# A change to a kernel

A Trainium2 kernel in raw Bass. Each change is traced through the code before it is run; then its result is given, and at the end why.

## The inputs

From the reference program:

~~~python
kernel_name = 'mk_xattn_ffn_d1_seqx_r4_4fec20'
~~~

The reference program's inputs, by name, type and shape:

~~~text
x: float32 [2, 1024, 256]
ctx_1024: float32 [2, 64, 256]
mask_BxS2_bk0: bool [2, 64]
L0_xattn_ln_x_w: float32 [256]
L0_xattn_ln_x_b: float32 [256]
L0_xattn_ln_l_w: float32 [256]
L0_xattn_ln_l_b: float32 [256]
L0_xattn_Wq: float32 [256, 512]
L0_xattn_Wkv: float32 [256, 1024]
L0_xattn_q_scale: float32 [64]
L0_xattn_k_scale: float32 [64]
L0_xattn_Wo: float32 [512, 256]
L0_xattn_ln_o_w: float32 [256]
L0_xattn_ln_o_b: float32 [256]
L0_ffn_router_w: float32 [256, 16]
L0_ffn_expert_bias: float32 [16]
L0_ffn_shared_w1: float32 [1, 256, 1024]
L0_ffn_shared_w2: float32 [1, 256, 1024]
L0_ffn_shared_w3: float32 [1, 1024, 256]
L0_ffn_routed_w1: float32 [16, 256, 256]
L0_ffn_routed_w2: float32 [16, 256, 256]
L0_ffn_routed_w3: float32 [16, 256, 256]
~~~

## The kernel

This version passes the check below. Parts that the changes do not touch are left out, as marked.

~~~python
from contextlib import ExitStack
import concourse.bass as bass
from concourse import mybir
F32 = mybir.dt.float32
F32R = mybir.dt.float32r
I32 = mybir.dt.int32
ACT = mybir.ActivationFunctionType
ALU = mybir.AluOpType
AX = mybir.AxisListType
B, S, D = 2, 1024, 256
M = 64
H, DH = 8, 64
INNER = H * DH
P = 128
DK = D // P
TQ = S // P
TK = TQ + 1
NT = B * TQ
BH = B * H
QC = 512
CH = S // QC
STEPS = CH * TK
SCALE = 8.0
LN_EPS, L2_EPS = 1e-5, 1e-12
MASKED = -1e30
E, HID = 16, 256
SH = 1024
SU = SH // P
GR = 512
NG = NT * P // GR
TOP = 2
NS = (TOP * NT * P + E * (P - 1)) // P
FAR = 99.0
KEYS = S + M
PIECES = [(0, 384), (384, 384), (768, KEYS - 768)]
NP_ = len(PIECES) * TQ
def wait(eng, sem, value):
    if isinstance(value, int) and value <= 0:
        return
    eng.wait_ge(sem, value)
def build(nc, x, ctx, mask, ln_x_w, ln_x_b, ln_l_w, ln_l_b, wq, wkv, q_scale, k_scale, wo,
          ln_o_w, ln_o_b, router_w, expert_bias, sw1, sw2, sw3, rw1, rw2, rw3, out, dbg=None):
    es = ExitStack()
    def sb(name, shape, dt=F32, stack=es):
        return stack.enter_context(nc.sbuf_tensor(name, shape, dt))
    def sem(name):
        return es.enter_context(nc.semaphore(name))
    xs_dram = nc.dram_tensor("slot_rows", (NS * P, D), F32, kind="Internal").ap()
    ys_dram = nc.dram_tensor("slot_results", (NS * P, D), F32, kind="Internal").ap()
    ident = sb("ident", [P, P])
# ... lines 51 to 55 left out
    qks = sb("qks", [P, 2])
# ... lines 57 to 69 left out
    first = ExitStack()
# ... lines 71 to 95 left out
    cst.enter_context(nc.sbuf_tensor("rest_of_first", [P, (nc.sbuf_bytes_remaining - first_end) // 4], F32))
    att = ExitStack()
    on = sb("on", [P, TQ, BH, DH], stack=att)
    kn = sb("kn", [P, BH, TK, DH], stack=att)
    vn = sb("vn", [P, BH, TK, DH + 1], stack=att)
    dup = sb("dup", [P, TQ + TK, 2, DH], stack=att)
    qT1 = [sb(f"q_hi_lo{i}", [P, S], F32R, att) for i in range(2)]
    qT2 = [sb(f"q_hi_max{i}", [P, S], F32R, att) for i in range(2)]
    kT1 = [sb(f"k_hi_hi{i}", [P, TK * P], F32R, att) for i in range(2)]
    kT2 = [sb(f"k_lo_one{i}", [P, TK * P], F32R, att) for i in range(2)]
    prob = sb("prob", [P, 3, QC], stack=att)
    mx = sb("mx", [P, TQ, len(PIECES)], stack=att)
    mbias = [sb(f"mbias{i}", [P, 1], stack=att) for i in range(2)]
    mm = sb("mm", [P, TQ], stack=att)
    zneg = sb("zneg", [P, TQ, DH + 1], stack=att)
    rec = sb("rec", [P, 2, QC // P], stack=att)
    maskrow = sb("maskrow", [P, BH, M], stack=att)
    firstrow = sb("firstrow", [P, P], stack=att)
# ... lines 114 to 126 left out
    rt.enter_context(nc.sbuf_tensor("below_routing", [P, (B * H * TQ * DH) + 3 * NT * D], F32))
# ... lines 128 to 148 left out
    OVER_D = -(-rt_bytes // (4 * DK * 2 * HID))
    rt.close()
    cst.close()
    bank = [es.enter_context(nc.psum_tensor(f"bank{i}", [P, 512], F32)) for i in range(8)]
# ... lines 153 to 157 left out
    q_made, k_made, v_made = sem("q_made"), sem("k_made"), sem("v_made")
    sq_ready, ssq_ready, nrm_ready = sem("sq_ready"), sem("ssq_ready"), sem("nrm_ready")
    q_used, k_used, v_used = sem("q_used"), sem("k_used"), sem("v_used")
    dup_ready, heads_turned, scaled, split = sem("dup_ready"), sem("heads_turned"), sem("scaled"), sem("split")
    piece_made, piece_used = sem("piece_made"), sem("piece_used")
    neg_ready, neg_turned, neg_row = sem("neg_ready"), sem("neg_turned"), sem("neg_row")
    scores_made, probs_ready, pv_done = sem("scores_made"), sem("probs_ready"), sem("pv_done")
# ... lines 165 to 184 left out
    NC_CONST = 20
    def pair_loop(eng, body, n):
        body(0)
        with eng.Fori(1, n - 1) as t:
            body(t)
        body(n - 1)
    def head_loop(eng, body):
        body(0, 0, True)
        body(1, 1, True)
        with eng.Fori(1, BH // 2 - 1) as i:
            body(2 * i, 0, True)
            body(2 * i + 1, 1, True)
        body(BH - 2, 0, True)
        body(BH - 1, 1, False)
    def inside(s):
        return not isinstance(s, int) or 0 <= s < NS
    def slot_loop(eng, body):
        for c in range(4):
            body(c, 0, c)
        with eng.Fori(1, NS // 4) as i:
            for c in range(4):
                body(4 * i + c, i, c)
        for s in range(NS // 4 * 4, NS + 2):
            body(s, s // 4, s % 4)
    piece_steps, at = {}, 0
    for s in range(5, 16):
        n = 3 if s >= 14 else 2
        piece_steps[s] = range(at, at + n)
        at += n
    assert at == NP_
    TURNS = [("k", 0, 4), ("k", 4, 4), ("k", 8, 1), ("q", 0, 4), ("q", 4, 4)]
    NTURN = len(TURNS)
    TURN_BANK = [6, 7, 6, 7, 6]
    NEG_BANK = [7, 6]
    GB = NG - 1
    FIRST = 2
    COUNT_AT = 17
    def beside(n):
        t = FIRST + n // 2
        return t if n >= 0 and n % 2 == 0 and t < TQ else None
    def cbanks(t):
        i = 4 if t == 0 else 6
        return bank[i], bank[i + 1]
    block = es.enter_context(nc.Block())
    @block.sync
    def _(sp):
# ... lines 231 to 236 left out
        def load_x(t, kind):
            wait(sp, x_used, t)
            for b in range(B):
                if kind == "latent":
                    sp.dma_start(xin[:, b, :], x[b, bass.ds(t * P, P), :]).then_inc(x_loaded, 16)
                else:
                    for r in range(P // M):
                        sp.dma_start(xin[r * M:(r + 1) * M, b, :], ctx[b, :, :]).then_inc(x_loaded, 16)
        load_x(0, "latent")
        for k in range(DK):
            sp.dma_start(wqkv[:, k, 0:INNER], wq[k * P:(k + 1) * P, :]).then_inc(c, 16)
            sp.dma_start(wqkv[:, k, INNER:], wkv[k * P:(k + 1) * P, :]).then_inc(c, 16)
        for r in range(2):
            sp.dma_start(qks[r * DH:(r + 1) * DH, 0:1], q_scale.rearrange("(p a) -> p a", a=1)).then_inc(c, 16)
            sp.dma_start(qks[r * DH:(r + 1) * DH, 1:2], k_scale.rearrange("(p a) -> p a", a=1)).then_inc(c, 16)
        for b in range(B):
            sp.dma_start(mask_i[:, b:b + 1], mask[b, :].rearrange("(m a) -> m a", a=1)).then_inc(c, 16)
# ... lines 254 to 259 left out
        for s in range(NS):
            sp.dma_start(xs_dram[s * P:(s + 1) * P, :], zrow[:, :]).then_inc(xs_zeroed, 16)
        sp.wait_ge(q_used, NT)
        sp.wait_ge(k_used, NT + B)
        sp.wait_ge(v_used, NT + B)
        sp.dma_start(wo_sb[:, :, :], wo.rearrange("(k p) d -> p k d", p=P)).then_inc(c_loaded, 16)
        sp.dma_start(lno[:, 0, :], ln_o_w.rearrange("(a d) -> a d", a=1).to_broadcast([P, D])).then_inc(c_loaded, 16)
        sp.dma_start(lno[:, 1, :], ln_o_b.rearrange("(a d) -> a d", a=1).to_broadcast([P, D])).then_inc(c_loaded, 16)
        sp.dma_start(ebias[:, :], expert_bias.rearrange("(a d) -> a d", a=1).to_broadcast([P, E])).then_inc(c_loaded, 16)
        def load_res(t):
            wait(sp, xres_used, t - 1)
            for b in range(B):
                sp.dma_start(xres[:, t % 2, b, :], x[b, bass.ds(t * P, P), :]).then_inc(xres_loaded[t % 2], 16)
        load_res(0)
        load_res(1)
        sp.wait_ge(o_ready, CH * BH)
        sp.wait_ge(scaled, NTURN * BH)
        for w, src in enumerate((sw1, sw2)):
            sp.dma_start(w12s[:, :, w, :], src[0].rearrange("(k p) h -> p k h", p=P)).then_inc(ws_loaded, 16)
        sp.dma_start(w3s[:, :, :], sw3[0].rearrange("(u p) d -> p u d", p=P)).then_inc(ws_loaded, 16)
        for t in range(2, TQ):
            load_res(t)
        def load_w12(e):
            sp.dma_start(w12r[:, e, :, 0:HID], rw1[e].rearrange("(k p) h -> p k h", p=P)).then_inc(wr_loaded, 16)
            sp.dma_start(w12r[:, e, :, HID:], rw2[e].rearrange("(k p) h -> p k h", p=P)).then_inc(wr_loaded, 16)
# ... lines 285 to 293 left out
        def slot(s, i, c):
            if inside(s + 3):
                wait(sp, slot_turned, s)
                sp.dma_start(xsl[:, (c + 3) % 4, :], xs_dram[bass.ds((s + 3) * P, P), :])\
                    .then_inc(slot_loaded[(c + 3) % 4], 16)
            if inside(s - 2):
                sp.wait_ge(yo_ready, s - 1)
                sp.dma_start(ys_dram[bass.ds((s - 2) * P, P), :], yo[:, c % 2, :]).then_inc(yo_stored[c % 2], 16)
# ... lines 302 to 309 left out
    def _(pool):
# ... lines 311 to 316 left out
        g.memset(maskf[:, :], MASKED)
        g.memset(zero[:, :], 0.0)
        g.memset(zrow[:, :], 0.0)
        g.memset(zneg[:, :, :], 0.0)
        g.memset(vn[:, :, :, DH:DH + 1], 1.0)
        g.drain()
        for i in range(2):
            g.memset(qT2[i][DH:P, :].bitcast(F32), 0.0)
            g.memset(kT2[i][DH:P, :].bitcast(F32), 0.0)
        g.drain()
        g.affine_select(out=ident[:, :], in_=ident[:, :], compare_op=ALU.not_equal, fill=1.0,
                        base=0, pattern=[[-1, P]], channel_multiplier=1)
        g.drain()
        g.memset(firstrow[0:1, :], 1.0)
        g.drain()
        for i in range(2):
            last = g.memset(kT2[i][DH:DH + 1, :].bitcast(F32), 1.0)
        last.then_inc(consts_made, 1)
        g.drain().then_inc(zeros_made, 1)
        pool.wait_ge(consts_loaded, 16 * NC_CONST)
        for b in range(B):
            for h in range(H):
# ... lines 339 to 341 left out
                                ALU.add, ALU.mult)
        g.tensor_scalar(qks[:, 0:1], qks[:, 0:1], SCALE, None, ALU.mult)
        g.drain().then_inc(masks_made, 1)
        pool.wait_ge(q_used, NT)
        pool.wait_ge(k_used, NT + B)
        def duplicate(hh):
            wait(pool, heads_turned, NTURN * hh)
            kin = kn[:, hh, :, :].unsqueeze(2).to_broadcast([P, TK, 2, DH])
            qin = on[:, :, hh, :].unsqueeze(2).to_broadcast([P, TQ, 2, DH])
            g.tensor_copy(dup[:, TQ:, :, :], kin)
            g.tensor_copy(dup[:, 0:TQ, :, :], qin).then_inc(dup_ready, 1)
        duplicate(0)
        with pool.Fori(1, BH) as hh:
            duplicate(hh)
        pool.wait_ge(o_ready, CH * BH)
        g.memset(upper[:, :], 1.0)
        g.memset(allones[:, :], 1.0)
# ... lines 359 to 363 left out
        g.affine_select(out=upper[:, :], in_=upper[:, :], compare_op=ALU.is_gt, fill=0.0,
                        base=0, pattern=[[1, P]], channel_multiplier=-1)
        g.drain().then_inc(d_consts, 1)
        pool.wait_ge(c_loaded, 64)
        def add_bias(t):
            pool.wait_ge(xres_loaded[t % 2], 32 * (t // 2 + 1))
            g.tensor_tensor(xres[:, t % 2, :, :], xres[:, t % 2, :, :], lno[:, 1, :].unsqueeze(1).to_broadcast([P, 2, D]),
                            ALU.add).then_inc(xres_ready, 1)
        add_bias(0)
        add_bias(1)
        for t in range(TQ):
            for k in range(2):
                pool.wait_ge(cvar_ready, 2 * t + k + 1)
                g.tensor_scalar(sd[:, :, :], mv[:, :, 1:2], LN_EPS, None, ALU.add)
                g.drain()
                g.tensor_tensor(rs[:, :, :], sd[:, :, :], half[:, :, :], ALU.pow).then_inc(crs_ready, 1)
            if t + 2 < TQ:
                add_bias(t + 2)
        pool.wait_ge(routed, 1)
        pool.wait_ge(xs_zeroed, 16 * NS)
        for n in range(NT):
            for k in range(TOP):
# ... lines 386 to 396 left out
    def _(pe):
        mm_ = nc.tensor.matmul
        pe.wait_ge(consts_made, 1)
        def turn_x(t):
            pe.wait_ge(xnorm_ready, t + 1)
            for c in range(B):
                for k in range(DK):
                    last = nc.tensor.transpose(bank[c][:, k * P:(k + 1) * P], xn2[:, c, k * P:(k + 1) * P], ident[:, :])
                last.then_inc(xt_turned, 1)
        def project(n, c, j):
            made, used = ((q_made, q_used), (k_made, k_used), (v_made, v_used))[j]
            pe.wait_ge(xT_ready, n + 1)
            wait(pe, used, n - 1)
            for k in range(DK):
                last = mm_(bank[2 + 3 * c + j][:, :], xT[:, c, k, :], wqkv[:, k, j * INNER:(j + 1) * INNER],
                           start=(k == 0), stop=(k == DK - 1))
            last.then_inc(made, 1)
        turn_x(0)
        def stage_a(t):
            for j in range(3):
                project(2 * t, 0, j)
            for j in range(2):
                project(2 * t + 1, 1, j)
            turn_x(t + 1)
            project(2 * t + 1, 1, 2)
        pe.wait_ge(consts_loaded, 16 * NC_CONST)
        pair_loop(pe, stage_a, TQ)
        for c in range(B):
            for j in (1, 2):
                project(NT + c, c, j)
        pe.wait_ge(q_used, NT)
        pe.wait_ge(k_used, NT + B)
        pe.wait_ge(v_used, NT + B)
        pe.wait_ge(masks_made, 1)
        def turn_head(hh, g):
            what, first, n = TURNS[g]
            if g == 0:
                pe.wait_ge(dup_ready, hh + 1)
                wait(pe, neg_row, 2 * hh)
            elif g == 1:
                wait(pe, neg_row, 2 * hh - 1)
            else:
                pe.wait_ge(split, NTURN * hh + g - 1)
            first += TQ if what == "k" else 0
            for j in range(n):
                last = nc.tensor.transpose(bank[TURN_BANK[g]][:, j * P:(j + 1) * P],
                                           dup[:, first + j, :, :].rearrange("p a d -> p (a d)"), ident[:, :])
            last.then_inc(heads_turned, 1)
        def piece(hh, p, k):
            tile, c = divmod(k, len(PIECES))
            first, n = PIECES[c]
            if k == 0:
                pe.wait_ge(split, NTURN * hh + 4)
            if tile == TQ // 2 and c == 0:
                pe.wait_ge(split, NTURN * hh + 5)
            wait(pe, piece_used, NP_ * hh + k - 1)
            dst = bank[2 + k % 2]
            last = mm_(dst[:, 0:n], qT1[p][:, tile * P:(tile + 1) * P], kT1[p][:, first:first + n],
                       start=True, stop=(c < 2))
            if c == 2:
                last = mm_(dst[:, n - M:n], firstrow[:, :], maskrow[:, hh, :], start=False, stop=True)
            last.then_inc(piece_made, 1)
        def turn_neg(hh, p):
            pe.wait_ge(neg_ready, hh + 1)
            for z in range(2):
                pe.wait_ge(split, NTURN * hh + (4 if z == 0 else 5))
                for j in range(4):
                    last = nc.tensor.transpose(bank[NEG_BANK[z]][0:DH + 1, j * P:(j + 1) * P],
                                               zneg[:, 4 * z + j, :], ident[:, :])
                last.then_inc(neg_turned, 1)
        def score_tile(hh, p, s):
            c, kt = divmod(s, TK)
            if s == 0:
                pe.wait_ge(neg_row, 2 * hh + 1)
            if s == TK:
                pe.wait_ge(neg_row, 2 * hh + 2)
            if s >= 2:
                pe.wait_ge(probs_ready, STEPS * hh + s - 1)
            mm_(bank[s % 2][:, :], kT1[p][:, kt * P:(kt + 1) * P], qT1[p][:, c * QC:(c + 1) * QC],
                start=True, stop=False)
            mm_(bank[s % 2][:, :], kT2[p][:, kt * P:(kt + 1) * P], qT2[p][:, c * QC:(c + 1) * QC],
                start=False, stop=True).then_inc(scores_made, 1)
        def weigh(hh, s):
            c, kt = divmod(s, TK)
            pe.wait_ge(probs_ready, STEPS * hh + s + 1)
            if kt == 0:
                wait(pe, o_ready, CH * hh + c - 1)
            for j in range(QC // P):
                last = mm_(bank[4 + c][:, j * (DH + 1):(j + 1) * (DH + 1)], prob[:, s % 3, j * P:(j + 1) * P],
                           vn[:, hh, kt, :], start=(kt == 0 and j == 0), stop=(kt == TK - 1),
                           skip_group_check=True)
            last.then_inc(pv_done, 1)
        for g in range(NTURN):
            turn_head(0, g)
        for k in range(NP_):
            piece(0, 0, k)
        turn_neg(0, 0)
        def stage_b(hh, p, prepare):
            for s in range(STEPS):
                score_tile(hh, p, s)
                if prepare and s < NTURN:
                    turn_head(hh + 1, s)
                if prepare:
                    for k in piece_steps.get(s, ()):
                        piece(hh + 1, 1 - p, k)
                if s:
                    weigh(hh, s - 1)
            if prepare:
                turn_neg(hh + 1, 1 - p)
            weigh(hh, STEPS - 1)
        head_loop(pe, stage_b)
        pe.wait_ge(o_ready, CH * BH)
        pe.wait_ge(c_loaded, 64)
        def turn_o(t):
            for c, free in ((1, xf_moved), (0, logits_ready)):
                if t >= FIRST:
                    wait(pe, free, t)
                for j in range(4):
                    src = on[:, t, c * H + 2 * j:c * H + 2 * j + 2, :].rearrange("p a d -> p (a d)")
                    last = nc.tensor.transpose(cbanks(t)[c][:, j * P:(j + 1) * P], src, ident[:, :])
                last.then_inc(o_turned, 1)
        def project_o(t):
            pe.wait_ge(oT_ready, 2 * t + 2)
            for c in range(B):
                for j in range(4):
                    last = mm_(cbanks(t)[0][:, c * D:(c + 1) * D], oT[:, t % 2, c, j * P:(j + 1) * P], wo_sb[:, j, :],
                               start=(c == 0 and j == 0), stop=(j == 3), skip_group_check=True)
            last.then_inc(y_made, 1)
        def turn_xf(t):
            pe.wait_ge(xf_ready, t + 1)
            for c in range(B):
                for k in range(DK):
                    last = nc.tensor.transpose(cbanks(t)[1][:, (c * DK + k) * P:(c * DK + k + 1) * P],
                                               xf[:, 2 * t + c, k * P:(k + 1) * P], ident[:, :])
            last.then_inc(xf_turned, 1)
        def route(t):
            pe.wait_ge(xf_moved, t + 1)
            pe.wait_ge(y_used, t + 1)
            for c in range(B):
                n = 2 * t + c
                for k in range(DK):
                    last = mm_(cbanks(t)[0][:, c * E:(c + 1) * E], xfT[:, k, n * P:(n + 1) * P], wr[:, k, :],
                               start=(c == 0 and k == 0), stop=(k == DK - 1), skip_group_check=True)
            last.then_inc(logits_made, 1)
# ... lines 541 to 543 left out
        def count_tokens():
            pe.wait_ge(taken_ready, 1)
            pe.wait_ge(d_consts, 1)
            pe.wait_ge(logits_ready, TQ)
            mm_(bank[6][:, 0:E], upper[:, :], taken[:, :], start=True, stop=True)
            mm_(bank[7][:, 0:E], allones[:, :], taken[:, :], start=True, stop=True).then_inc(counts_made, 1)
        def hidden(g, u):
            n = SU * g + u
            wait(pe, hid_ready, n - 1)
            for w in range(2):
                for k in range(DK):
                    last = mm_(bank[2 * (u % 2) + w][:, :], w12s[:, k, w, u * P:(u + 1) * P],
                               xfT[:, k, bass.ds(g * GR, GR)], start=(k == 0), stop=(k == DK - 1))
            last.then_inc(hid_made, 1)
        def down(g, u):
            pe.wait_ge(hid_ready, SU * g + u + 1)
            if u == 0:
                wait(pe, ysh_added, g)
            for j in range(4):
                last = mm_(bank[4 + j // 2][:, (j % 2) * D:(j % 2 + 1) * D], gsh[:, u % 2, j * P:(j + 1) * P],
                           w3s[:, u, :], start=(u == 0 and j % 2 == 0), stop=(u == SU - 1), skip_group_check=True)
            if u == SU - 1:
                last.then_inc(ysh_made, 1)
# ... lines 567 to 590 left out
        def turn_slot(s, i, c):
            pe.wait_ge(slot_loaded[c % 4], 16 * (i + c // 4 + 1))
            for k in range(DK):
                last = nc.tensor.transpose(bank[c % 2][:, k * P:(k + 1) * P], xsl[:, c % 4, k * P:(k + 1) * P],
                                           ident[:, :])
            last.then_inc(slot_turned, 1)
        def slot_hidden(s, p):
            e = nc.tensor.value_load(exps[0:1, bass.ds(s, 1)], min_val=0, max_val=E - 1)
            pe.wait_ge(slotT_ready, s + 1)
            wait(pe, rg_ready, s - 1)
            for k in range(DK):
                last = mm_(bank[2 + p][:, :], xsT[:, p, k, :], w12r[:, e, k, :],
                           start=(k == 0), stop=(k == DK - 1))
            last.then_inc(rh_made, 1)
        def turn_hidden(s, p):
            pe.wait_ge(rg_ready, s + 1)
            for k in range(2):
                last = nc.tensor.transpose(bank[4 + p][:, k * P:(k + 1) * P], rg[:, p, k * P:(k + 1) * P], ident[:, :])
            last.then_inc(rg_turned, 1)
        def slot_down(s, p):
            e = nc.tensor.value_load(exps[0:1, bass.ds(s, 1)], min_val=0, max_val=E - 1)
            pe.wait_ge(rgT_ready, s + 1)
            wait(pe, yo_ready, s - 1)
            for k in range(2):
                last = mm_(bank[6 + p][:, 0:D], rgT[:, p, k * P:(k + 1) * P], w3r[:, e, k, :],
                           start=(k == 0), stop=(k == 1))
            last.then_inc(ry_made, 1)
        def slot(s, i, c):
            if inside(s):
                slot_hidden(s, c % 2)
            if inside(s + 1):
                turn_slot(s + 1, i, c + 1)
            if inside(s - 1):
                turn_hidden(s - 1, (c + 1) % 2)
            if inside(s - 2):
                slot_down(s - 2, c % 2)
# ... lines 627 to 632 left out
    def _(act):
        a = nc.scalar.activation
        act.wait_ge(eps_made, 1)
        def deviations(first):
            act.wait_ge(var_ready, first)
            a(sd[:, :, :], mv[:, :, 1:2], ACT.Sqrt, bias=eps[:, :]).then_inc(sd_ready, 1)
        def affine(n, c, kind):
            act.wait_ge(xt_turned, n + 1)
            wait(act, v_made, n - 1)
            for k in range(DK):
                last = a(xT[:, c, k, :], bank[c][:, k * P:(k + 1) * P], ACT.Identity,
                         scale=lnw[:, kind, 0, k:k + 1], bias=lnw[:, kind, 1, k:k + 1])
            last.then_inc(xT_ready, 1)
        def square(n, c, i):
            wait(act, ssq_ready, n)
            act.wait_ge((q_made, k_made)[i], n + 1)
            a(sq[:, i, :], bank[2 + 3 * c + i][:, :], ACT.Square).then_inc(sq_ready, 1)
        def keep_v(t, n, c):
            act.wait_ge(v_made, n + 1)
            a(vn[:, c * H:(c + 1) * H, t, 0:DH], bank[4 + 3 * c][:, :].rearrange("p (h d) -> p h d", d=DH),
              ACT.Copy).then_inc(v_used, 1)
        def norms(n):
            act.wait_ge(ssq_ready, n + 1)
            a(nrm[:, :], ssq[:, :], ACT.Sqrt).then_inc(nrm_ready, 1)
# ... lines 657 to 683 left out
        act.wait_ge(masks_made, 1)
        act.wait_ge(zeros_made, 1)
        act.wait_ge(k_used, NT + B)
        def scale_head(hh, p, g):
            what, first, n = TURNS[g]
            act.wait_ge(heads_turned, NTURN * hh + g + 1)
            cols = slice(first * P, (first + n) * P)
            src = bank[TURN_BANK[g]]
            if what == "k":
                a(kT1[p][:, cols], src[:, 0:n * P], ACT.Copy, scale=qks[:, 1:2]).then_inc(scaled, 1)
            else:
                a(qT1[p][:, cols], src[:, 0:n * P], ACT.Copy, scale=qks[:, 0:1])
                a(qT2[p][0:DH, cols], src[0:DH, 0:n * P], ACT.Copy, scale=qks[0:DH, 0:1]).then_inc(scaled, 1)
        def keep_neg(hh, p):
            for z in range(2):
                act.wait_ge(neg_turned, 2 * hh + z + 1)
                a(qT2[p][DH:DH + 1, z * QC:(z + 1) * QC], bank[NEG_BANK[z]][DH:DH + 1, :],
                  ACT.Copy).then_inc(neg_row, 1)
        def exponentials(hh, p, s):
            act.wait_ge(scores_made, STEPS * hh + s + 1)
            wait(act, pv_done, STEPS * hh + s - 2)
            bias = mbias[p][:, :] if s % TK == TK - 1 else zero[:, :]
            a(prob[:, s % 3, :], bank[s % 2][:, :], ACT.Exp, bias=bias).then_inc(probs_ready, 1)
        for g in range(NTURN):
            scale_head(0, 0, g)
        keep_neg(0, 0)
        def stage_b(hh, p, prepare):
            for s in range(STEPS):
                exponentials(hh, p, s)
                if prepare and s < NTURN:
                    scale_head(hh + 1, 1 - p, s)
            if prepare:
                keep_neg(hh + 1, 1 - p)
        head_loop(act, stage_b)
        def copy_oT(t):
            for i, c in enumerate((1, 0)):
                act.wait_ge(o_turned, 2 * t + i + 1)
                a(oT[:, t % 2, c, :], cbanks(t)[c][:, :], ACT.Copy).then_inc(oT_ready, 1)
        def copy_xfT(t):
            act.wait_ge(xf_turned, t + 1)
            src = cbanks(t)[1][:, :].rearrange("p (c k n) -> p k c n", c=B, k=DK)
            dst = xfT[:, :, 2 * t * P:(2 * t + 2) * P].rearrange("p k (c n) -> p k c n", c=B)
            a(dst, src, ACT.Copy).then_inc(xf_moved, 1)
        def copy_logits(t):
            act.wait_ge(logits_made, t + 1)
            a(logits[:, 2 * t:2 * t + 2, :], cbanks(t)[0][:, 0:2 * E].rearrange("p (c e) -> p c e", c=B),
              ACT.Copy).then_inc(logits_ready, 1)
        for step in (copy_oT, copy_xfT, copy_logits):
            for t in range(FIRST):
                step(t)
        def shared(g):
            for u in range(SU):
# ... lines 736 to 744 left out
                act.wait_ge(hid_made, n + 1)
                wait(act, hid_ready, n - 1)
                a(sil[:, u % 2, :], bank[2 * (u % 2)][:, :], ACT.Silu).then_inc(sil_ready, 1)
                if beside(n - 1) is not None:
# ... lines 749 to 751 left out
        def copy_slotT(s, p):
            act.wait_ge(slot_turned, s + 1)
            a(xsT[:, p, :, :], bank[p][:, 0:D].rearrange("p (k n) -> p k n", k=DK), ACT.Copy).then_inc(slotT_ready, 1)
        def slot_silu(s, p):
            act.wait_ge(rh_made, s + 1)
            wait(act, rg_ready, s - 1)
            a(sil[:, p, 0:HID], bank[2 + p][:, 0:HID], ACT.Silu).then_inc(rsil_ready, 1)
        def copy_result(s, p, before):
            act.wait_ge(ry_made, s + 1)
            wait(act, yo_stored[p], 16 * before)
            a(yo[:, p, :], bank[6 + p][:, 0:D], ACT.Copy).then_inc(yo_ready, 1)
        def slot(s, i, c):
            if inside(s):
                slot_silu(s, c % 2)
            if inside(s + 1):
                copy_slotT(s + 1, (c + 1) % 2)
            if inside(s - 2):
                copy_result(s - 2, c % 2, 2 * i + (c - 2) // 2)
# ... lines 770 to 774 left out
    def _(dve):
        v = nc.vector
        def moments(src, made):
            for c in range(B):
                v.bn_stats(st[:, c, :], src(c))
            v.drain()
            for c in range(B):
                last = v.bn_aggr(mv[:, c, :], st[:, c, :])
            last.then_inc(made, 1)
        def normalise(dst, src, done=None):
            v.reciprocal(rs[:, :, :], sd[:, :, :])
            v.drain()
            for c in range(B):
                last = v.tensor_scalar(dst(c), src(c), mv[:, c, 0:1], rs[:, c, :], ALU.subtract, ALU.mult)
            if done is not None:
                last.then_inc(done, 1)
            v.drain()
# ... lines 792 to 805 left out
        def l2norm(t, n, c, latent, sq_at):
            parts = ((0, q_used, on), (1, k_used, kn)) if latent else ((1, k_used, kn),)
            for j, (i, _, _) in enumerate(parts):
                dve.wait_ge(sq_ready, sq_at + j + 1)
                last = v.tensor_reduce(ssq[:, i * H:(i + 1) * H], sq[:, i, :].rearrange("p (h d) -> p h d", d=DH),
                                       AX.X, ALU.add)
            last.then_inc(ssq_ready, 1)
            dve.wait_ge(nrm_ready, n + 1)
            v.tensor_scalar(rnr[:, :], nrm[:, :], L2_EPS, None, ALU.max)
            v.drain()
            v.reciprocal(rnr[:, :], rnr[:, :])
            v.drain()
            for i, used, dst in parts:
                rows = dst[:, t, c * H:(c + 1) * H, :] if i == 0 else dst[:, c * H:(c + 1) * H, t, :]
                v.tensor_tensor(rows, bank[2 + 3 * c + i][:, :].rearrange("p (h d) -> p h d", d=DH),
                                rnr[:, i * H:(i + 1) * H].unsqueeze(2).to_broadcast([P, H, DH]),
                                ALU.mult).then_inc(used, 1)
            v.drain()
        norm_pair(0, 0)
        def stage_a(t):
            if not (isinstance(t, int) and t == 0):
                l2norm(t - 1, 2 * t - 1, 1, True, 2 * (2 * t - 1))
            norm_pair(t + 1, 1 if isinstance(t, int) and t == TQ - 1 else 0)
            l2norm(t, 2 * t, 0, True, 2 * (2 * t))
        pair_loop(dve, stage_a, TQ)
        l2norm(TQ - 1, NT - 1, 1, True, 2 * (NT - 1))
        for c in range(B):
            l2norm(TQ, NT + c, c, False, 2 * NT + c)
        dve.wait_ge(masks_made, 1)
        def split_head(hh, p, g):
            what, first, n = TURNS[g]
            cols = slice(first * P, (first + n) * P)
            src = bank[TURN_BANK[g]]
            dve.wait_ge(scaled, NTURN * hh + g + 1)
            if what == "k":
                v.scalar_tensor_tensor(kT2[p][0:DH, cols], src[0:DH, 0:n * P], qks[0:DH, 1:2], kT1[p][0:DH, cols],
                                       ALU.mult, ALU.subtract).then_inc(split, 1)
            else:
                v.scalar_tensor_tensor(qT1[p][DH:P, cols], src[DH:P, 0:n * P], qks[DH:P, 0:1], qT1[p][DH:P, cols],
                                       ALU.mult, ALU.subtract).then_inc(split, 1)
        def reduce_piece(hh, k):
            tile, c = divmod(k, len(PIECES))
            dve.wait_ge(piece_made, NP_ * hh + k + 1)
            v.tensor_reduce(mx[:, tile, c:c + 1], bank[2 + k % 2][:, 0:PIECES[c][1]], AX.X, ALU.max)\
                .then_inc(piece_used, 1)
        def negate(hh, p):
            v.tensor_scalar(mbias[p][:, :], maskf[:, bass.ds(hh, 1)], 0.0, None, ALU.add)
            v.drain()
            v.tensor_reduce(mm[:, :], mx[:, :, :], AX.X, ALU.max)
            v.drain()
            wait(dve, neg_turned, 2 * hh)
            v.tensor_scalar(zneg[:, :, DH], mm[:, :], -1.0, None, ALU.mult).then_inc(neg_ready, 1)
        def divide(hh, c):
            dve.wait_ge(pv_done, STEPS * hh + TK * (c + 1))
            sums = bank[4 + c][:, 0:4 * (DH + 1)].rearrange("p (j d) -> p j d", d=DH + 1)
            v.reciprocal(rec[:, c, :], sums[:, :, DH])
            v.drain()
            v.tensor_tensor(on[:, 4 * c:4 * c + 4, hh, :], sums[:, :, 0:DH],
                            rec[:, c, :].unsqueeze(2).to_broadcast([P, 4, DH]), ALU.mult).then_inc(o_ready, 1)
        for g in range(NTURN):
            split_head(0, 0, g)
        for k in range(NP_):
            reduce_piece(0, k)
        negate(0, 0)
        def stage_b(hh, p, prepare):
            for s in range(STEPS):
                if prepare and s < NTURN:
                    split_head(hh + 1, 1 - p, s)
                if prepare:
                    for k in piece_steps.get(s, ()):
                        reduce_piece(hh + 1, k)
                if s == TK:
                    divide(hh, 0)
            if prepare:
                negate(hh + 1, 1 - p)
            divide(hh, 1)
        head_loop(dve, stage_b)
        v.drain()
        dve.wait_ge(c_loaded, 64)
        def product(g, u):
            n = SU * g + u
            dve.wait_ge(sil_ready, n + 1)
            v.tensor_tensor(gsh[:, u % 2, :], sil[:, u % 2, :], bank[2 * (u % 2) + 1][:, :], ALU.mult).then_inc(hid_ready, 1)
        def add_shared(g):
            dve.wait_ge(ysh_made, g + 1)
            for j in range(2):
                rows = x2[:, 4 * g + 2 * j:4 * g + 2 * j + 2, :]
                last = v.tensor_tensor(rows, bank[4 + j][:, :].rearrange("p (c d) -> p c d", c=2), rows, ALU.add)
            last.then_inc(ysh_added, 1)
            v.drain()
        def stage_c(t):
            def variances(src):
                for c in range(B):
                    v.bn_stats(st[:, c, :], src(c))
                v.drain()
                for c in range(B):
                    last = v.bn_aggr(mv[:, c, :], st[:, c, :])
                last.then_inc(cvar_ready, 1)
                v.drain()
# ... lines 905 to 927 left out
        def shared_product():
            nonlocal hid
            product(hid // SU, hid % SU)
            hid += 1
            if hid % SU == 1 and hid > 1:
                add_shared(hid // SU - 1)
# ... lines 934 to 939 left out
        def over_tiles(ap):
            return ap.unsqueeze(1).to_broadcast([P, NT, E])
        def over_experts(ap):
            return ap.unsqueeze(2).to_broadcast([P, NT, E])
# ... lines 944 to 970 left out
        src, step = 1, 1
# ... lines 972 to 976 left out
        before = work[src]
# ... lines 978 to 989 left out
        src, step = 0, 1
# ... lines 991 to 1026 left out
        def slot_product(s, p):
            dve.wait_ge(rsil_ready, s + 1)
            wait(dve, rg_turned, s - 1)
            v.tensor_tensor(rg[:, p, :], sil[:, p, 0:HID], bank[2 + p][:, HID:], ALU.mult).then_inc(rg_ready, 1)
        def copy_hidT(s, p):
            dve.wait_ge(rg_turned, s + 1)
            wait(dve, ry_made, s - 1)
            v.tensor_copy(rgT[:, p, :], bank[4 + p][:, 0:HID]).then_inc(rgT_ready, 1)
        def slot(s, i, c):
            if inside(s - 1):
                copy_hidT(s - 1, (c + 1) % 2)
            if inside(s):
                slot_product(s, c % 2)
        slot_loop(dve, slot)
        def combine(n):
            dve.wait_ge(gathered[n % 4], 32 * (n // 4 + 1))
            for k in range(TOP):
                last = v.scalar_tensor_tensor(x2[:, n, :], gat[n % 4][:, k, :], gate[:, n, k:k + 1], x2[:, n, :],
                                              ALU.mult, ALU.add)
                if k < TOP - 1:
                    v.drain()
            last.then_inc(combined, 1)
# ... lines 1049 to 1061 left out
_INS = ["x", "ctx_1024", "mask_BxS2_bk0", "L0_xattn_ln_x_w", "L0_xattn_ln_x_b", "L0_xattn_ln_l_w",
# ... lines 1063 to 1066 left out
def kernel(**inputs):
# ... lines 1068 to 1072 left out
    for name in _INS:
# ... lines 1074 to 1077 left out
        args.append(nc.dram_tensor(f"in_{name}", a.shape, mybir.dt.from_np(a.dtype), kind="ExternalInput").ap())
    out = nc.dram_tensor("out", (B, S, D), F32, kind="ExternalOutput").ap()
# ... lines 1080 to 1083 left out
~~~

## The check

Each version is built for the chip and then run in the instruction-level simulator with its race detector on. The run must end, and the outputs must be finite and agree with the reference within bounds. A version can fail by a data race, a semaphore race, a deadlock, NaN or inf, wrong values, a read of memory that it has not written, or a refusal by the build. The simulator fills memory that was never written with NaN and refuses most reads of bytes that still belong to an earlier tile.

## Change 1, to the kernel above

~~~diff
--- before.py
+++ after.py
@@ -98,7 +98,7 @@
     on = sb("on", [P, TQ, BH, DH], stack=att)
     kn = sb("kn", [P, BH, TK, DH], stack=att)
     vn = sb("vn", [P, BH, TK, DH + 1], stack=att)
-    dup = sb("dup", [P, TQ + TK, 2, DH], stack=att)
+    tiles = sb("tiles", [P, TK + 1 + TQ, DH], stack=att)
     qT1 = [sb(f"q_hi_lo{i}", [P, S], F32R, att) for i in range(2)]
     qT2 = [sb(f"q_hi_max{i}", [P, S], F32R, att) for i in range(2)]
     kT1 = [sb(f"k_hi_hi{i}", [P, TK * P], F32R, att) for i in range(2)]
@@ -107,7 +107,8 @@
     mx = sb("mx", [P, TQ, len(PIECES)], stack=att)
     mbias = [sb(f"mbias{i}", [P, 1], stack=att) for i in range(2)]
     mm = sb("mm", [P, TQ], stack=att)
-    zneg = sb("zneg", [P, TQ, DH + 1], stack=att)
+    zneg = sb("zneg", [P, DH + TQ], stack=att)
+    own_tile = sb("own_tile", [P, TQ], stack=att)
     rec = sb("rec", [P, 2, QC // P], stack=att)
     maskrow = sb("maskrow", [P, BH, M], stack=att)
     firstrow = sb("firstrow", [P, P], stack=att)
@@ -158,7 +159,7 @@
     q_made, k_made, v_made = sem("q_made"), sem("k_made"), sem("v_made")
     sq_ready, ssq_ready, nrm_ready = sem("sq_ready"), sem("ssq_ready"), sem("nrm_ready")
     q_used, k_used, v_used = sem("q_used"), sem("k_used"), sem("v_used")
-    dup_ready, heads_turned, scaled, split = sem("dup_ready"), sem("heads_turned"), sem("scaled"), sem("split")
+    collected, heads_turned, scaled, split = sem("collected"), sem("heads_turned"), sem("scaled"), sem("split")
     piece_made, piece_used = sem("piece_made"), sem("piece_used")
     neg_ready, neg_turned, neg_row = sem("neg_ready"), sem("neg_turned"), sem("neg_row")
     scores_made, probs_ready, pv_done = sem("scores_made"), sem("probs_ready"), sem("pv_done")
@@ -207,15 +208,30 @@
         for s in range(NS // 4 * 4, NS + 2):
             body(s, s // 4, s % 4)
     piece_steps, at = {}, 0
-    for s in range(5, 16):
-        n = 3 if s >= 14 else 2
+    for s in range(6, 16):
+        n = 3 if s in (7, 9, 12, 14) else 2
         piece_steps[s] = range(at, at + n)
         at += n
     assert at == NP_
-    TURNS = [("k", 0, 4), ("k", 4, 4), ("k", 8, 1), ("q", 0, 4), ("q", 4, 4)]
+    PREPARE_BANKS = (2, 3, 0, 1, 4, 5)
+    TURNS = (("k", 0, TQ // 2, 6), ("q", TQ + 2, TQ // 2, 7), ("ctx", TQ, 1, 6))
     NTURN = len(TURNS)
-    TURN_BANK = [6, 7, 6, 7, 6]
-    NEG_BANK = [7, 6]
+    TURN_AT = {0: 0, 1: 1, 3: 2}
+    ROUNDED = ("k even", "k odd", "q even", "q odd", "q again", "ctx")
+    ROUND_AT = {0: ("k even",), 1: ("k odd",), 2: ("q even", "q odd"), 3: ("q again",), 4: ("ctx",)}
+    REST = ("k even", "k odd", "q even", "q odd", "ctx")
+    REST_AT = {1: ("k even", "k odd"), 3: ("q even",), 4: ("q odd",), 5: ("ctx",)}
+    NEG_BANK = 7
+    def rounded(hh, what):
+        return len(ROUNDED) * hh + ROUNDED.index(what) + 1
+    def rest(hh, what):
+        return len(REST) * hh + REST.index(what) + 1
+    def tiles_of(buf, rows, odd):
+        cols = buf[rows, 0:TQ * P].rearrange("p (i a n) -> p i a n", a=2, n=P)
+        return cols[:, :, odd, :]
+    def turned(b, rows):
+        return bank[b][rows, :].rearrange("p (i n) -> p i n", n=P)
+    LOW, HIGH = slice(0, DH), slice(DH, P)
     GB = NG - 1
     FIRST = 2
     COUNT_AT = 17
@@ -273,7 +289,7 @@
         load_res(0)
         load_res(1)
         sp.wait_ge(o_ready, CH * BH)
-        sp.wait_ge(scaled, NTURN * BH)
+        sp.wait_ge(split, len(REST) * BH)
         for w, src in enumerate((sw1, sw2)):
             sp.dma_start(w12s[:, :, w, :], src[0].rearrange("(k p) h -> p k h", p=P)).then_inc(ws_loaded, 16)
         sp.dma_start(w3s[:, :, :], sw3[0].rearrange("(u p) d -> p u d", p=P)).then_inc(ws_loaded, 16)
@@ -317,7 +333,8 @@
         g.memset(maskf[:, :], MASKED)
         g.memset(zero[:, :], 0.0)
         g.memset(zrow[:, :], 0.0)
-        g.memset(zneg[:, :, :], 0.0)
+        g.memset(zneg[:, :], 0.0)
+        g.memset(own_tile[:, :], 0.0)
         g.memset(vn[:, :, :, DH:DH + 1], 1.0)
         g.drain()
         for i in range(2):
@@ -326,11 +343,13 @@
         g.drain()
         g.affine_select(out=ident[:, :], in_=ident[:, :], compare_op=ALU.not_equal, fill=1.0,
                         base=0, pattern=[[-1, P]], channel_multiplier=1)
+        g.affine_select(out=own_tile[:, :], in_=own_tile[:, :], compare_op=ALU.not_equal, fill=1.0,
+                        base=-DH, pattern=[[-1, TQ]], channel_multiplier=1)
         g.drain()
         g.memset(firstrow[0:1, :], 1.0)
         g.drain()
         for i in range(2):
-            last = g.memset(kT2[i][DH:DH + 1, :].bitcast(F32), 1.0)
+            last = g.memset(kT2[i][DH:DH + TQ, :].bitcast(F32), 1.0)
         last.then_inc(consts_made, 1)
         g.drain().then_inc(zeros_made, 1)
         pool.wait_ge(consts_loaded, 16 * NC_CONST)
@@ -342,17 +361,13 @@
                                 ALU.add, ALU.mult)
         g.tensor_scalar(qks[:, 0:1], qks[:, 0:1], SCALE, None, ALU.mult)
         g.drain().then_inc(masks_made, 1)
-        pool.wait_ge(q_used, NT)
-        pool.wait_ge(k_used, NT + B)
-        def duplicate(hh):
-            wait(pool, heads_turned, NTURN * hh)
-            kin = kn[:, hh, :, :].unsqueeze(2).to_broadcast([P, TK, 2, DH])
-            qin = on[:, :, hh, :].unsqueeze(2).to_broadcast([P, TQ, 2, DH])
-            g.tensor_copy(dup[:, TQ:, :, :], kin)
-            g.tensor_copy(dup[:, 0:TQ, :, :], qin).then_inc(dup_ready, 1)
-        duplicate(0)
+        def collect(hh):
+            pool.wait_ge(heads_turned, NTURN * hh)
+            g.tensor_copy(tiles[:, 0:TK, :], kn[:, hh, :, :])
+            g.tensor_copy(tiles[:, TK:TK + 1, :], kn[:, hh, TQ:TK, :])
+            g.tensor_copy(tiles[:, TK + 1:, :], on[:, :, hh, :]).then_inc(collected, 1)
         with pool.Fori(1, BH) as hh:
-            duplicate(hh)
+            collect(hh)
         pool.wait_ge(o_ready, CH * BH)
         g.memset(upper[:, :], 1.0)
         g.memset(allones[:, :], 1.0)
@@ -429,41 +444,33 @@
         pe.wait_ge(v_used, NT + B)
         pe.wait_ge(masks_made, 1)
         def turn_head(hh, g):
-            what, first, n = TURNS[g]
-            if g == 0:
-                pe.wait_ge(dup_ready, hh + 1)
+            what, first, n, b = TURNS[g]
+            if what == "k":
+                pe.wait_ge(collected, hh + 1)
+                wait(pe, split, len(REST) * hh)
+            elif what == "q":
                 wait(pe, neg_row, 2 * hh)
-            elif g == 1:
-                wait(pe, neg_row, 2 * hh - 1)
             else:
-                pe.wait_ge(split, NTURN * hh + g - 1)
-            first += TQ if what == "k" else 0
+                pe.wait_ge(split, rest(hh, "k odd"))
             for j in range(n):
-                last = nc.tensor.transpose(bank[TURN_BANK[g]][:, j * P:(j + 1) * P],
-                                           dup[:, first + j, :, :].rearrange("p a d -> p (a d)"), ident[:, :])
+                pair = tiles[:, first + 2 * j:first + 2 * j + 2, :].rearrange("p a d -> p (a d)")
+                last = nc.tensor.transpose(bank[b][:, j * P:(j + 1) * P], pair, ident[:, :])
             last.then_inc(heads_turned, 1)
-        def piece(hh, p, k):
+        def piece(hh, p, k, banks=(2, 3)):
             tile, c = divmod(k, len(PIECES))
             first, n = PIECES[c]
             if k == 0:
-                pe.wait_ge(split, NTURN * hh + 4)
-            if tile == TQ // 2 and c == 0:
-                pe.wait_ge(split, NTURN * hh + 5)
-            wait(pe, piece_used, NP_ * hh + k - 1)
-            dst = bank[2 + k % 2]
+                pe.wait_ge(split, rest(hh, "ctx"))
+            wait(pe, piece_used, NP_ * hh + k + 1 - len(banks))
+            dst = bank[banks[k % len(banks)]]
             last = mm_(dst[:, 0:n], qT1[p][:, tile * P:(tile + 1) * P], kT1[p][:, first:first + n],
                        start=True, stop=(c < 2))
             if c == 2:
                 last = mm_(dst[:, n - M:n], firstrow[:, :], maskrow[:, hh, :], start=False, stop=True)
             last.then_inc(piece_made, 1)
-        def turn_neg(hh, p):
+        def turn_neg(hh):
             pe.wait_ge(neg_ready, hh + 1)
-            for z in range(2):
-                pe.wait_ge(split, NTURN * hh + (4 if z == 0 else 5))
-                for j in range(4):
-                    last = nc.tensor.transpose(bank[NEG_BANK[z]][0:DH + 1, j * P:(j + 1) * P],
-                                               zneg[:, 4 * z + j, :], ident[:, :])
-                last.then_inc(neg_turned, 1)
+            nc.tensor.transpose(bank[NEG_BANK][0:DH + TQ, 0:P], zneg[:, :], ident[:, :]).then_inc(neg_turned, 1)
         def score_tile(hh, p, s):
             c, kt = divmod(s, TK)
             if s == 0:
@@ -489,22 +496,25 @@
         for g in range(NTURN):
             turn_head(0, g)
         for k in range(NP_):
-            piece(0, 0, k)
-        turn_neg(0, 0)
+            piece(0, 0, k, PREPARE_BANKS)
+        turn_neg(0)
         def stage_b(hh, p, prepare):
             for s in range(STEPS):
                 score_tile(hh, p, s)
-                if prepare and s < NTURN:
-                    turn_head(hh + 1, s)
+                if prepare and s in TURN_AT:
+                    turn_head(hh + 1, TURN_AT[s])
                 if prepare:
                     for k in piece_steps.get(s, ()):
                         piece(hh + 1, 1 - p, k)
-                if s:
-                    weigh(hh, s - 1)
-            if prepare:
-                turn_neg(hh + 1, 1 - p)
-            weigh(hh, STEPS - 1)
+                    if s == STEPS - 1:
+                        turn_neg(hh + 1)
+                if s >= 2:
+                    weigh(hh, s - 2)
+                elif not (isinstance(hh, int) and hh == 0):
+                    weigh(hh - 1, STEPS + s - 2)
         head_loop(pe, stage_b)
+        for s in (STEPS - 2, STEPS - 1):
+            weigh(BH - 1, s)
         pe.wait_ge(o_ready, CH * BH)
         pe.wait_ge(c_loaded, 64)
         def turn_o(t):
@@ -684,36 +694,39 @@
         act.wait_ge(masks_made, 1)
         act.wait_ge(zeros_made, 1)
         act.wait_ge(k_used, NT + B)
-        def scale_head(hh, p, g):
-            what, first, n = TURNS[g]
-            act.wait_ge(heads_turned, NTURN * hh + g + 1)
-            cols = slice(first * P, (first + n) * P)
-            src = bank[TURN_BANK[g]]
-            if what == "k":
-                a(kT1[p][:, cols], src[:, 0:n * P], ACT.Copy, scale=qks[:, 1:2]).then_inc(scaled, 1)
+        def round_part(hh, p, what):
+            if what == "ctx":
+                act.wait_ge(heads_turned, NTURN * hh + 3)
+                last = a(kT1[p][:, TQ * P:], bank[6][:, 0:P], ACT.Copy, scale=qks[:, 1:2])
+            elif what[0] == "k":
+                odd = what == "k odd"
+                rows = HIGH if odd else LOW
+                act.wait_ge(heads_turned, NTURN * hh + 1)
+                for dst in (LOW, HIGH):
+                    last = a(tiles_of(kT1[p], dst, odd), turned(6, rows), ACT.Copy, scale=qks[rows, 1:2])
+            elif what == "q again":
+                act.wait_ge(heads_turned, NTURN * hh + 2)
+                for odd, rows in enumerate((LOW, HIGH)):
+                    last = a(tiles_of(qT2[p], LOW, odd), turned(7, rows), ACT.Copy, scale=qks[rows, 0:1])
             else:
-                a(qT1[p][:, cols], src[:, 0:n * P], ACT.Copy, scale=qks[:, 0:1])
-                a(qT2[p][0:DH, cols], src[0:DH, 0:n * P], ACT.Copy, scale=qks[0:DH, 0:1]).then_inc(scaled, 1)
-        def keep_neg(hh, p):
-            for z in range(2):
-                act.wait_ge(neg_turned, 2 * hh + z + 1)
-                a(qT2[p][DH:DH + 1, z * QC:(z + 1) * QC], bank[NEG_BANK[z]][DH:DH + 1, :],
-                  ACT.Copy).then_inc(neg_row, 1)
+                odd = what == "q odd"
+                rows = HIGH if odd else LOW
+                act.wait_ge(heads_turned, NTURN * hh + 2)
+                last = a(tiles_of(qT1[p], rows, odd), turned(7, rows), ACT.Copy, scale=qks[rows, 0:1])
+            last.then_inc(scaled, 1)
         def exponentials(hh, p, s):
             act.wait_ge(scores_made, STEPS * hh + s + 1)
             wait(act, pv_done, STEPS * hh + s - 2)
             bias = mbias[p][:, :] if s % TK == TK - 1 else zero[:, :]
             a(prob[:, s % 3, :], bank[s % 2][:, :], ACT.Exp, bias=bias).then_inc(probs_ready, 1)
-        for g in range(NTURN):
-            scale_head(0, 0, g)
-        keep_neg(0, 0)
+        for what in ROUNDED:
+            round_part(0, 0, what)
         def stage_b(hh, p, prepare):
             for s in range(STEPS):
                 exponentials(hh, p, s)
-                if prepare and s < NTURN:
-                    scale_head(hh + 1, 1 - p, s)
-            if prepare:
-                keep_neg(hh + 1, 1 - p)
+                if prepare:
+                    for what in ROUND_AT.get(s, ()):
+                        round_part(hh + 1, 1 - p, what)
         head_loop(act, stage_b)
         def copy_oT(t):
             for i, c in enumerate((1, 0)):
@@ -832,29 +845,40 @@
         for c in range(B):
             l2norm(TQ, NT + c, c, False, 2 * NT + c)
         dve.wait_ge(masks_made, 1)
-        def split_head(hh, p, g):
-            what, first, n = TURNS[g]
-            cols = slice(first * P, (first + n) * P)
-            src = bank[TURN_BANK[g]]
-            dve.wait_ge(scaled, NTURN * hh + g + 1)
-            if what == "k":
-                v.scalar_tensor_tensor(kT2[p][0:DH, cols], src[0:DH, 0:n * P], qks[0:DH, 1:2], kT1[p][0:DH, cols],
+        def split_part(hh, p, what):
+            dve.wait_ge(scaled, rounded(hh, what))
+            if what == "ctx":
+                v.scalar_tensor_tensor(kT2[p][LOW, TQ * P:], bank[6][LOW, 0:P], qks[LOW, 1:2], kT1[p][LOW, TQ * P:],
                                        ALU.mult, ALU.subtract).then_inc(split, 1)
+                return
+            odd = what.endswith("odd")
+            rows = HIGH if odd else LOW
+            if what[0] == "k":
+                out_, src, scale, hi = tiles_of(kT2[p], LOW, odd), turned(6, rows), qks[rows, 1:2], kT1[p]
             else:
-                v.scalar_tensor_tensor(qT1[p][DH:P, cols], src[DH:P, 0:n * P], qks[DH:P, 0:1], qT1[p][DH:P, cols],
-                                       ALU.mult, ALU.subtract).then_inc(split, 1)
-        def reduce_piece(hh, k):
+                out_, src, scale, hi = tiles_of(qT1[p], LOW if odd else HIGH, odd), turned(7, rows), qks[rows, 0:1], qT1[p]
+            v.scalar_tensor_tensor(out_, src, scale, tiles_of(hi, rows, odd), ALU.mult, ALU.subtract).then_inc(split, 1)
+        def reduce_piece(hh, k, banks=(2, 3)):
             tile, c = divmod(k, len(PIECES))
             dve.wait_ge(piece_made, NP_ * hh + k + 1)
-            v.tensor_reduce(mx[:, tile, c:c + 1], bank[2 + k % 2][:, 0:PIECES[c][1]], AX.X, ALU.max)\
+            v.tensor_reduce(mx[:, tile, c:c + 1], bank[banks[k % len(banks)]][:, 0:PIECES[c][1]], AX.X, ALU.max)\
                 .then_inc(piece_used, 1)
         def negate(hh, p):
             v.tensor_scalar(mbias[p][:, :], maskf[:, bass.ds(hh, 1)], 0.0, None, ALU.add)
             v.drain()
             v.tensor_reduce(mm[:, :], mx[:, :, :], AX.X, ALU.max)
             v.drain()
-            wait(dve, neg_turned, 2 * hh)
-            v.tensor_scalar(zneg[:, :, DH], mm[:, :], -1.0, None, ALU.mult).then_inc(neg_ready, 1)
+            wait(dve, neg_turned, hh)
+            v.tensor_scalar(zneg[:, DH:], mm[:, :], -1.0, None, ALU.mult).then_inc(neg_ready, 1)
+        def keep_neg(hh, p):
+            dve.wait_ge(neg_turned, hh + 1)
+            rows = slice(DH, DH + TQ)
+            for z in range(CH):
+                n = TQ // CH
+                v.tensor_tensor(qT2[p][rows, z * QC:(z + 1) * QC].rearrange("p (t c) -> p t c", c=P),
+                                bank[NEG_BANK][rows, 0:P].unsqueeze(1).to_broadcast([TQ, n, P]),
+                                own_tile[rows, z * n:(z + 1) * n].unsqueeze(2).to_broadcast([TQ, n, P]),
+                                ALU.mult).then_inc(neg_row, 1)
         def divide(hh, c):
             dve.wait_ge(pv_done, STEPS * hh + TK * (c + 1))
             sums = bank[4 + c][:, 0:4 * (DH + 1)].rearrange("p (j d) -> p j d", d=DH + 1)
@@ -862,24 +886,31 @@
             v.drain()
             v.tensor_tensor(on[:, 4 * c:4 * c + 4, hh, :], sums[:, :, 0:DH],
                             rec[:, c, :].unsqueeze(2).to_broadcast([P, 4, DH]), ALU.mult).then_inc(o_ready, 1)
-        for g in range(NTURN):
-            split_head(0, 0, g)
+        v.tensor_copy(tiles[:, 0:TK, :], kn[:, 0, :, :])
+        v.tensor_copy(tiles[:, TK:TK + 1, :], kn[:, 0, TQ:TK, :])
+        v.tensor_copy(tiles[:, TK + 1:, :], on[:, :, 0, :]).then_inc(collected, 1)
+        for what in REST:
+            split_part(0, 0, what)
         for k in range(NP_):
-            reduce_piece(0, k)
+            reduce_piece(0, k, PREPARE_BANKS)
         negate(0, 0)
+        keep_neg(0, 0)
         def stage_b(hh, p, prepare):
             for s in range(STEPS):
-                if prepare and s < NTURN:
-                    split_head(hh + 1, 1 - p, s)
                 if prepare:
+                    for what in REST_AT.get(s, ()):
+                        split_part(hh + 1, 1 - p, what)
                     for k in piece_steps.get(s, ()):
                         reduce_piece(hh + 1, k)
-                if s == TK:
+                if s == 2 and not (isinstance(hh, int) and hh == 0):
+                    divide(hh - 1, 1)
+                if s == TK + 2:
                     divide(hh, 0)
             if prepare:
                 negate(hh + 1, 1 - p)
-            divide(hh, 1)
+                keep_neg(hh + 1, 1 - p)
         head_loop(dve, stage_b)
+        divide(BH - 1, 1)
         v.drain()
         dve.wait_ge(c_loaded, 64)
         def product(g, u):
~~~

### Trace

1. The diff in order.
 - `dup` (17·2·64 floats) becomes `tiles` [P,18,64]. `zneg` becomes [P,72]. `own_tile` [P,8] is new.
 - Semaphore `dup_ready` becomes `collected`.
 - `piece_steps` runs over 6..15. `TURNS` is rewritten, and new tables include `ROUNDED`, `REST` and `PREPARE_BANKS`, with helper views.
 - sync waits on `split` instead of `scaled`.
 - Pool: `own_tile` is built, `kT2` gets ones on rows 64:72, `collect` replaces `duplicate`, and two waits are removed.
 - PE: `turn_head`, `piece` and `turn_neg` are rewritten, and `weigh` lags by two steps and crosses heads.
 - ACT: `round_part`; `keep_neg` leaves this engine.
 - DVE: `split_part`, `keep_neg`, the first collection, and a later `divide`.

2. Space and counts. Bytes per partition change by 4608−8704, 288−2080 and +32, a net shrink. `piece_steps` covers 10 steps, four of them with 3 pieces: 20+4 = 24 = `NP_`, so the assert holds. `STEPS` is 18.

3. Are the `tiles` indices right? K occupies 0..7, ctx occupies 8 and 9, q occupies 10..17. `TURNS` starts at 0, 10 (`TQ + 2`) and 8. Each transpose puts the even tile on rows 0:64 and the odd tile on rows 64:128. `round_part` copies k_hi to both halves of `kT1`. For odd tiles `qT1` holds hi above and lo below. Both halves meet the same k_hi, so the sum is unchanged. `qT2` LOW gets q_hi for both parities. The indices agree.

4. Is the max row right? `own_tile` takes 1 where −64+p−t = 0, that is on row 64+t, column t. `zneg[:, DH:]` turned gives bank 7 rows 64..71. `keep_neg` multiplies by `own_tile`, so row 64+t is nonzero only in tile t's columns, and `kT2` has ones on those rows. Rows 72 and up stay zero from the memset. In `keep_neg` one input is PSUM and one is SBUF, both [8,4,128], which is legal on VectorE. In `split_part` the pointer scalar and the SBUF input both start at `rows`, so their quadrants agree.

5. Who writes `tiles`, and is it ordered? For head 0, DVE copies after `l2norm`'s closing `v.drain()` and increments `collected` to 1. Pool's `collect(1)` waits `heads_turned` >= 3. PE reaches that only after `collected` >= 1, `q_used` NT and `k_used` NT+B, so the removed Pool waits are implied. Pool's increment to 2 cannot meet PE's wait for 1. This closes for data and for the semaphore.

6. Banks 6 and 7. The ctx turn waits `rest(hh, "k odd")`, which follows `scaled` 2 of that head, so ACT and DVE have finished with bank 6. The next k turn waits `split` 5·hh. The ctx split waits for the sixth `scaled`, which lies behind "q again". `turn_neg` overwrites bank 7 after `neg_ready`, later than that split. The next q turn waits `neg_row` 2·hh, after both `keep_neg` reads. All are closed.

7. Six banks for head 0. Piece k waits `piece_used` >= k−5, so piece k−6 has been reduced. k=6 waits 1; k=23 waits 18. Stage A's readers of banks 2 to 7 are covered by `q_used`, `k_used` and `v_used`. Banks 0 and 1 were released by `xT_ready`. Head 0's first score waits `neg_row` 1, after all 24 reductions. Closed.

8. Can the lag deadlock? PE step s runs score s, then weigh s−2. Score s waits for the exponential of s−2, which needs weigh s−5, already issued at step s−3. DVE's `divide(hh, 0)` at step 11 needs weigh 8, issued at step 10. `divide(hh-1, 1)` at step 2 needs weigh 17 of the previous head, issued at step 1. `turn_neg` at step 17 needs the pieces, the last of them issued at step 15, and DVE's work before them, both divides included. No cycle appears.

9. Accumulator banks 4 and 5. `weigh(hh,0)` at step 2 waits `o_ready` 2·hh−1, which is `divide(hh-1,0)`. `weigh(hh,9)` waits 2·hh. Both are ordered.

10. Score banks across the head boundary. `mm_(bank[s % 2]...)` is guarded by `if s >= 2: pe.wait_ge(probs_ready, STEPS * hh + s - 1)`, which the diff leaves alone. At s=0 and s=1 there is no `probs_ready` wait. Before the change, `weigh(hh, STEPS - 1)` closed each stage and waited `probs_ready` >= 18·(hh+1), so both exponentials were finished. That call now comes from `weigh(hh - 1, STEPS + s - 2)` after the next head's score. Does anything else cover it?

11. Values for head 0 into head 1. At step 16, score 16 goes to bank 0. At step 17, score 17 goes to bank 1 after `probs_ready` >= 16 (exponentials 0..15). Next come `turn_neg(1)` and `weigh(0,15)`, which also waits 16. Then `score_tile(1,0)` waits only `neg_row` >= 3 and writes bank 0. ACT's `exponentials(0,16)` reads bank 0 and would raise `probs_ready` to 17. PE has not waited for 17.

12. Does `neg_row` >= 3 imply it? `keep_neg(1)` on DVE follows `neg_turned` 2, and `neg_ready` follows the reductions of head 1's pieces. DVE's last direct wait on ACT is the ctx part, `scaled` 12, which ACT issues after exponential 4 of head 0. `divide(0,0)` needs `pv_done` 9, which brings in exponential 8. Nothing on that chain needs exponential 16, so this pair is unordered.

13. Step 1 of head 1. After score 0, `turn_head(2,0)` waits `collected` 3 and `split` 10. The third collection, Pool's second, needs `heads_turned` 6, which is old. Then `weigh(0,16)` waits `probs_ready` 17. `score_tile(1,1)` writes bank 1 with 17 known, while `exponentials(0,17)` still has to read bank 1 and makes it 18. The wait for 18 is in `weigh(0,17)`, after this matmul. Here too the read and write are unordered. In time they are close: once exponential 16 is done, only four small matmuls separate PE from score 1, while ACT is starting a 512-column exponential. The Trainium skill's PSUM page says that a TensorE write and a ScalarE read of one bank and quadrant together raise a collision, and the hardware does not arbitrate.

14. Remaining places. `prob[:, s % 3]` reuse is held by `pv_done`, since 18 divides by 3. `mbias[1-p]` is rewritten after ACT has passed the prior head. `kT1`/`qT1` of the other parity are rewritten after `heads_turned`, which follows the older scores on PE. sync's `split` 80 with `o_ready` 32 covers the last readers of the printed buffers. Bodies of `norm_pair`, `shared`, `stage_c` and `kernel` are partly left out; the finding needs none of them.

15. Weighing. Layout, arithmetic, the new operands and the other bank handoffs close. The score write into banks 0 and 1 at the start of each head from 1 on has no order against ACT's last two exponentials of the head before. The missing edges exist on every schedule, and finite wrong values could only follow from them. The forecast is a data race on PSUM, first at head 1.

Verdict before the run: it fails with a data race (chance of passing: 5 in 100).

### Result

The version failed with a data race.

~~~text
PsumBankConflict: PSUM bank conflict (core 0): DVE READ(bank7) and the earlier Activation READ(bank7) both use PSUM bank 7, partitions 0-31, and nothing orders them: the earlier instruction is Activation instruction #130 and engine DVE is only synchronized with Activation instructions through #128.
Prior Instruction I-3957 : ACT Activation wait:S[heads_turned]>=2 out=[dt.float32r@q_hi_max0_set:[[1024, 64], [256, 4], [1, 128]]] in=[dt.float32@bank7_set:[[512, 64], [1, 512]], 0, dt.float32@qks_set:[[2, 64], [1, 1]], 0] func=ActivationFunctionType.Copy 
Current Instruction I-4995 : DVE TensorScalarPtr wait:S[scaled]>=3 out=[dt.float32r@q_hi_lo0_set+65536:[[1024, 64], [256, 4], [1, 128]]] in=[dt.float32@bank7_set:[[512, 64], [1, 512]], dt.float32@qks_set:[[2, 64], [1, 1]], dt.float32r@q_hi_lo0_set:[[1024, 64], [256, 4], [1, 128]]] op0=AluOpType.mult reverse0=False op1=AluOpType.subtract reverse1=False apply_transpose=False is_tensor_scalar_addr=False is_scalar_tensor_tensor=True is_tensor_tensor_scan=False negate_second_output=False  update:S[split]++1
~~~

## Trying a fix

The message names two reads of bank 7, partitions 0-31. ACT's #130 is the first copy of "q again" for head 0; DVE's TensorScalarPtr is `split_part` "q even". DVE knows ACT through #128, because `rounded(hh, "q even")` gives `scaled` >= 3, while "q odd" is #129 and "q again" begins at #130. "q again" reads both halves, so "q odd" at `scaled` >= 4 collides likewise. Step 6 closed this bank against PE writes only. "k even" is safe: ACT's "k odd" reads bank 6's other quadrants. Both q splits must wait for `scaled` 5 of their head; making ACT wait for `split` instead would add an edge backwards. The separate gap in steps 10 to 13 is mended too: scores 0 and 1 need `probs_ready` across heads.

~~~diff
--- before.py
+++ after.py
@@ -478,6 +478,5 @@
             if s == TK:
                 pe.wait_ge(neg_row, 2 * hh + 2)
-            if s >= 2:
-                pe.wait_ge(probs_ready, STEPS * hh + s - 1)
+            wait(pe, probs_ready, STEPS * hh + s - 1)
             mm_(bank[s % 2][:, :], kT1[p][:, kt * P:(kt + 1) * P], qT1[p][:, c * QC:(c + 1) * QC],
                 start=True, stop=False)
@@ -847,5 +846,5 @@
         dve.wait_ge(masks_made, 1)
         def split_part(hh, p, what):
-            dve.wait_ge(scaled, rounded(hh, what))
+            dve.wait_ge(scaled, rounded(hh, "q again" if what[0] == "q" else what))
             if what == "ctx":
                 v.scalar_tensor_tensor(kT2[p][LOW, TQ * P:], bank[6][LOW, 0:P], qks[LOW, 1:2], kT1[p][LOW, TQ * P:],
~~~

The q splits start after ACT's last bank 7 read of the head; "q again" itself waits only for `heads_turned`, and what stands ahead of it on ACT needs only DVE work that comes before those q splits, so no cycle arises. `REST_AT` already places "q even" at step 3, beside ACT's "q again". Score s of a later head now waits for 18·hh + s − 1 exponentials; exponentials 16 and 17 need `pv_done` only through `weigh` 14, already issued. The remaining risk is another pair of readers on one bank. Chance of passing: 85 in 100.

The patched version passed the check.

The pass confirms the two mends together; neither hunk ran alone, the score-bank mend is not proven by a run, and the patched version was not run on a chip. The patch cures the fault. It gives up the overlap of the "q even" split with ACT's "q odd" and "q again". "Both q splits must wait for `scaled` 5" is too strong: signalling after each half's own two reads would also do.

## Why change 1 failed

The deciding rule is on the Trainium skill's PSUM page: two engines on one bank and quadrant need an order, reads against reads included. Before the change each turn had one signal: `scaled` rose after the second of its two q copies, and the split waited for that. The score banks fall under the same rule, and there `weigh(hh, STEPS - 1)` gave the order.

A chip would be harmed if the reads overlap. The PSUM page measures a ScalarE read with a VectorE read as raising `PSUM_COLLISION` and returning wrong data. This kernel's timing on a chip: not run.

The trace in hindsight. The forecast of a data race was right. Its cause was not the reported one: steps 10 to 13 blame the score writes into banks 0 and 1, while the run stopped on bank 7. Step 6 is false in "All are closed": it checks handoffs between turns and misses "q again" beside the q splits. Step 15 is false in "the other bank handoffs close" and "first at head 1": the reported pair is in head 0.

By the code, the trace's own fault is real as well. The patched version removes it: `wait(pe, probs_ready, STEPS * hh + s - 1)` is now called at every step, with 17 and 18 at head 1's first two scores; only at head 0's first two is it skipped, its value being 0 or less. No run shows that fault separately.

To carry over. When a change splits an engine's reads of one PSUM bank into several signalled parts, check that each part is ordered, by a wait on either side, against every access that another engine makes to the same bank and quadrant, reads against reads included.
